# Macaron block: routed-expert feed-forward, differential attention with rotary embedding, second feed-forward

A Trainium2 kernel in raw Bass, and a series of changes to it. Each change is traced through the code, then its result is given.

The kernel runs three layer norms, a mixture-of-experts feed-forward, differential attention with rotary embedding, and a second feed-forward over 1024 rows held as eight tiles of 128 partitions. The tensor engine does transposes and matmuls into eight PSUM banks, the Vector and Scalar engines evacuate them, Pool does padding, splitting and indirect gathers and scatters, and the sync queue issues most of the plain loads and stores. Each engine has its own instruction stream, and explicit semaphores with running counts order every access that crosses engines. Attention is a software pipeline over 32 groups, eight per batch, in which Pool prepares padded operands three groups ahead in rings of eight and four slots. Routed tiles pass through a DRAM slot buffer in loops whose trip count is read at run time.

## The inputs

The reference program's inputs, by name, type and shape:

~~~text
L0_attn_x: float32 [4, 256, 256]
L0_attn_Wq: float32 [256, 256]
L0_attn_Wk: float32 [256, 128]
L0_attn_Wv: float32 [256, 128]
L0_attn_Wo: float32 [256, 256]
L0_attn_lam_q1: float32 [8]
L0_attn_lam_k1: float32 [8]
L0_attn_lam_q2: float32 [8]
L0_attn_lam_k2: float32 [8]
L0_attn_g: float32 [16]
L0_ffn_router_w: float32 [8, 256]
L0_ffn_gate_up_proj: float32 [8, 256, 1024]
L0_ffn_down_proj: float32 [8, 512, 256]
L0_ffn_shared_gate_w: float32 [256, 512]
L0_ffn_shared_up_w: float32 [256, 512]
L0_ffn_shared_down_w: float32 [512, 256]
~~~

## The kernel

This version passes the check below. Parts that the changes do not touch are left out, as marked.

~~~python
from contextlib import ExitStack
import math
import concourse.bass as bass
from concourse import mybir
ALU = mybir.AluOpType
ACT = mybir.ActivationFunctionType
AX_X = mybir.AxisListType.X
F32 = mybir.dt.float32
F32R = mybir.dt.float32r
BF16 = mybir.dt.bfloat16
I32 = mybir.dt.int32
U32 = mybir.dt.uint32
P = 128
BATCH, SEQ, DIM = 4, 256, 256
TILES = BATCH * SEQ // P
HALVES = SEQ // P
KC = DIM // P
EXPERTS, INNER = 8, 512
SHARED = EXPERTS
FC = INNER // P
ROUTED_MAX = TILES + EXPERTS - 1
ROUTED_SLOTS = ROUTED_MAX + 1
HEADS, KV_HEADS = 16, 8
QSUB, KSUB = 2 * HEADS, 2 * KV_HEADS
HD = DIM // HEADS // 2
VD = 2 * HD
SLOT = 32
GROUPS = QSUB // 4
SPAN = 3 * P
LN_EPS, RMS_EPS = 1e-5, 1e-6
LAMBDA_INIT = 0.8 - 0.6 * math.exp(-0.3 * 12)
ALL_GROUPS = BATCH * GROUPS
LAG_B, LAG_PV, LAG_DIF, LAG_SUM, AHEAD = 2, 3, 4, 5, 3
FIRST = 5
RING, RING_T = 8, 4
SET_OF = {("A", 0): 0, ("A", 1): 1, ("B", 0): 0, ("B", 1): 2}
ROWS_A, ROWS_B = 3 * HD, 3 * HD + 2
TURNS = TILES // 2
LESS = (0, 1, TILES, TILES + 1)
N_CONST = 16
N_SMALL, N_LATE = 2, 5 + P // VD
WARM_UP = (3, 1, 1, 1, 1, 1, 0)
QK_LIMIT = 2.0 ** 60
N_QKV = DIM + 2 * KV_HEADS * VD
def bass_macaron(nc, x_in, wq, wk, wv, wo, lam_q1, lam_k1, lam_q2, lam_k2, g, router_t, gate_up,
                 down, sh_gate, sh_up, sh_down, ident_in, tables_in, rope_in, out):
    x_rows = x_in.rearrange("b (i p) d -> (b i p) d", p=P)
    out_rows = out.rearrange("b (i p) d -> (b i p) d", p=P)
    with ExitStack() as ctx:
        def sb(name, shape, dt=F32):
            return ctx.enter_context(nc.sbuf_tensor(name, shape, dt))
        def sem(name):
            return ctx.enter_context(nc.semaphore(name))
        w_gu = sb("w_gu", [P, EXPERTS + 1, KC, 2 * INNER])
        w_dn = sb("w_dn", [P, EXPERTS + 1, FC, DIM])
        w_qkv = sb("w_qkv", [P, KC, N_QKV])
        w_o = sb("w_o", [P, KC, DIM])
        w_rt = sb("w_rt", [P, KC, EXPERTS])
# ... lines 59 to 117 left out
        rot_sin = probs[:, 0:2, 1, :].rearrange("p a (n d) -> p a n d", d=HD)
        q_pad = sb("q_pad", [P, RING, HALVES, 4, SLOT], F32R)
        k_pad = sb("k_pad", [P, RING_T, HALVES, 4, SLOT], F32R)
        ident_r = sb("ident_r", [P, P], F32R)
        qk_t = sb("qk_t", [P, RING_T, 2, SEQ], F32R)
        qm_t = sb("qm_t", [P, 2, SEQ], F32R)
        blk_max = sb("blk_max", [P, 4 * RING_T, 4])
        neg_max = sb("neg_max", [P, HALVES, 4 * RING_T])
        o_t = x_t[:].rearrange("p c t -> p (c t)")
        o_inv = sb("o_inv", [P, HALVES, 4])
        o_sc = sb("o_sc", [P, 2, HALVES, 4, VD])
        o_sq = sb("o_sq", [P, 2, HALVES, 2, VD])
        o_ms = sb("o_ms", [P, TILES * HEADS])
        o_me = sb("o_me", [P, TILES * HEADS])
        o_rs = sb("o_rs", [P, TILES * HEADS])
        attn = moved
        ps = ctx.enter_context(nc.psum_tensor("ps", [P, 8, 512], F32))
        B_GATE, B_UP, B_HT, B_XT, B_Y, B_LOGIT, B_RANK, B_COUNT = range(8)
        B_TURN = (B_HT, B_XT)
        B_MISC, B_O = 6, 7
        slots = nc.dram_tensor("slots", (ROUTED_SLOTS * P, DIM), F32).ap()
        s_x = [sem(f"x_loaded_{f}") for f in range(TURNS)]
        s_gathered = [sem(f"gathered_{j}") for j in range(TILES)]
        s_ident = sem("identity_loaded")
        s_small = sem("small_loaded")
        s_late = sem("attention_vectors_loaded")
        s_wsh = sem("shared_weights_loaded")
        s_wex = sem("expert_weights_loaded")
        s_watt = sem("attention_weights_loaded")
        s_tables = sem("tables_ready")
        s_const = sem("pool_constants")
        s_zero = sem("slots_zeroed")
        s_lam = sem("lambda_steps")
# ... lines 151 to 200 left out
        class Chain:
            def __init__(self, eng, s, base=0, passed=None):
                self.eng, self.s, self.base, self.passed, self.n = eng, s, base, passed, 0
            def step(self, ins):
                self.n += 1
                ins.then_inc(self.s, 1)
                self.eng.wait_ge(self.s, self.base + self.n)
                if self.passed is not None:
                    self.eng.sem_inc(self.passed, 1)
        def one(t, j):
            return t[:, bass.ds(j, 1), :].rearrange("p a d -> p (a d)")
        def rows_of(t, b, g, cols):
            return t[:, bass.ds((b + g // GROUPS) * HALVES, HALVES), cols]
        def attention_steps(eng, step, before_loop=None, after_scores=None):
            for u in range(FIRST):
                step(0, u)
            if before_loop is not None:
                before_loop()
            with eng.Fori(0, BATCH - 1) as b:
                for u in range(FIRST, FIRST + GROUPS):
                    step(b, u)
            for u in range(FIRST + (BATCH - 1) * GROUPS, ALL_GROUPS + LAG_SUM):
                step(0, u)
                if u == ALL_GROUPS + LAG_B - 1 and after_scores is not None:
                    after_scores()
        def tile_count(eng, less=0):
            at = LESS.index(less)
            return eng.value_load(n_tiles[0:1, at:at + 1], min_val=2 * TILES - less,
                                  max_val=TILES + ROUTED_MAX - less)
        @block.sync
        def _(sp):
            sp.dma_start(ident[:], ident_in).then_inc(s_ident, 16)
            for f in range(TURNS):
                sp.dma_start(x_res[:, 2 * f:2 * f + 2, :], x_rows[2 * f * P:2 * (f + 1) * P, :]
                             .rearrange("(j p) d -> p j d", p=P)).then_inc(s_x[f], 16)
            sp.dma_start(w_rt[:], router_t.rearrange("(c p) e -> p c e", p=P)).then_inc(s_small, 16)
            sp.dma_start(work[:, 0, :], tables_in.rearrange("p n m -> p (n m)")).then_inc(s_small, 16)
            sp.wait_ge(s_const, 1)
            sp.wait_ge(s_wsh, 16 * 3)
            sp.dma_start(slots.rearrange("(i p) d -> p i d", p=P),
                         zero_row[:].unsqueeze(1).to_broadcast([P, ROUTED_SLOTS, DIM]))\
                .then_inc(s_zero, 16)
            for e in range(EXPERTS):
                sp.dma_start(w_gu[:, e], gate_up[e].rearrange("(c p) f -> p c f", p=P))\
                    .then_inc(s_wex, 16)
                sp.dma_start(w_dn[:, e], down[e].rearrange("(c p) d -> p c d", p=P))\
                    .then_inc(s_wex, 16)
            for w, at in ((wq, 0), (wk, DIM), (wv, DIM + KV_HEADS * VD)):
                sp.dma_start(w_qkv[:, :, at:at + w.shape[1]], w.rearrange("(c p) n -> p c n", p=P))\
                    .then_inc(s_watt, 16)
            sp.dma_start(w_o[:], wo.rearrange("(c p) n -> p c n", p=P)).then_inc(s_watt, 16)
            sp.dma_start(rope[:], rope_in.rearrange("(i p) a d -> p i a d", p=P)).then_inc(s_late, 16)
            for n, v in enumerate((lam_q1, lam_k1, lam_q2, lam_k2)):
                sp.dma_start(lam_in[:, n, :], v.rearrange("(a d) -> a d", a=1).to_broadcast([P, HD]))\
                    .then_inc(s_late, 16)
            for h in range(P // VD):
                sp.dma_start(g_col[h * VD:(h + 1) * VD, :], g.rearrange("(d a) -> d a", a=1))\
                    .then_inc(s_late, 16)
            for k in range(2):
                s = ffn[k]
                sp.wait_ge(s["scattered"], 16 * TILES)
                sp.wait_ge(s["plan_ready"], 2)
                routed, last = tile_count(sp, TILES), tile_count(sp, TILES + 1)
                sp.dma_start(x_tile[:], slots[0:P, :]).then_inc(s["tile_loaded"], 16)
                sp.wait_ge(s["tile_turned"], 1)
                sp.dma_start(x_tile[:], slots[P:2 * P, :]).then_inc(s["tile_loaded"], 16)
                with sp.Fori(1, routed) as r:
                    sp.wait_ge(s["tile_turned"], r + 1)
                    sp.dma_start(x_tile[:], slots[bass.ds((r + 1) * P, P), :])\
                        .then_inc(s["tile_loaded"], 16)
                    sp.wait_ge(s["y_ready"], r + TILES)
                    sp.dma_start(slots[bass.ds((r - 1) * P, P), :], y_tile[:])\
                        .then_inc(s["y_stored"], 16)
                sp.wait_ge(s["y_ready"], routed + TILES)
                sp.dma_start(slots[bass.ds(last * P, P), :], y_tile[:])\
                    .then_inc(s["y_stored"], 16)
            with sp.Fori(0, TILES) as j:
                sp.wait_ge(s_res, 2 * TILES + j + 1)
                sp.dma_start(out_rows[bass.ds(j * P, P), :], one(x_res, j)).then_inc(s_out, 16)
            sp.wait_ge(s_out, 16 * TILES)
        @block.gpsimd
        def _(pool):
            chain = Chain(pool, s_pool)
            pool.memset(zero_row[:], 0.0).then_inc(s_const, 1)
            pool.memset(ones_b[:], 1.0).then_inc(s_const, 1)
            pool.memset(ones8[:], 1.0).then_inc(s_const, 1)
            pool.memset(minus_half[:], -0.5).then_inc(s_const, 1)
            pool.iota(iota8[:], [[1, EXPERTS]], base=-EXPERTS, channel_multiplier=0,
                      allow_small_or_imprecise_dtypes=True).then_inc(s_const, 1)
            pool.iota(steps[:], [[1, ROUTED_MAX + 1]], base=0, channel_multiplier=0,
                      allow_small_or_imprecise_dtypes=True).then_inc(s_const, 1)
            pool.iota(steps_128[:], [[P, TILES]], base=0, channel_multiplier=0,
                      allow_small_or_imprecise_dtypes=True).then_inc(s_const, 1)
            pool.memset(blk_max[:, :, 0:1], 3e38).then_inc(s_const, 1)
            for at, less in enumerate(LESS):
                pool.memset(n_base[:, at:at + 1], float(TILES - less)).then_inc(s_const, 1)
            pool.memset(k_pad[:].bitcast(F32), 1.0).then_inc(s_const, 1)
            pool.memset(q_pad[:].bitcast(F32), 0.0).then_inc(s_const, 1)
            pool.memset(v_pad[:], 0.0).then_inc(s_const, 1)
            pool.wait_ge(s_const, N_CONST - 1)
            pool.memset(v_pad[:, :, :, VD:VD + 1], 1.0).then_inc(s_const, 1)
            pool.wait_ge(s_const, N_CONST)
            def loop_wait(s, value):
                pool.wait_ge(s, value)
                pool.sem_inc(s_passed, 1)
            def rstd_of(n, j):
                pool.wait_ge(s_mv, n * TILES + j + 1)
                chain.step(pool.tensor_scalar(var_eps[:, j:j + 1], mean_var[:, j, 1:2], LN_EPS, None,
                                              ALU.add))
                pool.tensor_tensor(rstd[:, j:j + 1], var_eps[:, j:j + 1], minus_half[:], ALU.pow)\
                    .then_inc(s_rstd, 1)
            def route(k):
                s = ffn[k]
                pool.wait_ge(s["score_ready"], 1)
                for j in range(TILES):
                    pool.tensor_tensor(moved[:, j, :], xn[:, j, :],
                                       score[:, j:j + 1].to_broadcast([P, DIM]), ALU.mult)\
                        .then_inc(s["scaled_ready"], 1)
                pool.wait_ge(s["pos_ready"], 1)
                pool.wait_ge(s["scaled_ready"], TILES)
                if k == 0:
                    pool.wait_ge(s_zero, 16)
                for j in range(TILES):
                    pool.indirect_dma_start(
                        out=slots, out_offset=bass.IndirectOffsetOnAxis(ap=pos_u[:, j:j + 1], axis=0),
                        in_=moved[:, j, :], in_offset=None).then_inc(s["scattered"], 16)
                pool.wait_ge(s["plan_ready"], 2)
                routed = tile_count(pool, TILES)
                pool.wait_ge(s["scattered"], 16 * TILES)
                loop_wait(s["y_stored"], routed * 16)
                behind = 4
                for j in range(TILES + behind * (k == 0)):
                    if j < TILES:
                        pool.indirect_dma_start(
                            out=moved[:, j, :], out_offset=None, in_=slots,
                            in_offset=bass.IndirectOffsetOnAxis(ap=pos_u[:, j:j + 1], axis=0))\
                            .then_inc(s_gathered[j], 16)
                    if k == 0 and j >= behind:
                        rstd_of(1, j - behind)
            def split(b, g):
                r = g % RING
                qd = slice(4 * (g % GROUPS) * HD, (4 * (g % GROUPS) + 4) * HD)
                q = rows_of(xn, b, g, qd).rearrange("p i (n d) -> p i n d", d=HD)
                k = rows_of(k_all, b, g, qd).rearrange("p i (n d) -> p i n d", d=HD)
                if g >= RING:
                    loop_wait(s_pv, b * GROUPS + g - RING + 1)
                vd = slice(g % GROUPS * VD, (g % GROUPS + 1) * VD)
                pool.tensor_copy(v_pad[:, r, :, 0:VD], rows_of(v_all, b, g, vd)).then_inc(s_hi, 1)
                for at in (0, 2):
                    pool.tensor_copy(q_pad[:, r, :, :, at * HD:(at + 1) * HD], q).then_inc(s_hi, 1)
                for at in (0, 1):
                    pool.tensor_copy(k_pad[:, g % RING_T, :, :, at * HD:(at + 1) * HD], k).then_inc(s_hi, 1)
                loop_wait(s_hi, (b * GROUPS + g + 1) * 5)
                pool.tensor_tensor(q_pad[:, r, :, :, HD:2 * HD], q,
                                   q_pad[:, r, :, :, 0:HD].bitcast(F32), ALU.subtract).then_inc(s_pad, 1)
                pool.tensor_tensor(k_pad[:, g % RING_T, :, :, 2 * HD:3 * HD], k,
                                   k_pad[:, g % RING_T, :, :, 0:HD].bitcast(F32), ALU.subtract).then_inc(s_pad, 1)
            def rotary():
                pool.wait_ge(s_late, 16 * N_LATE)
                low, high = slice(0, HD // 2), slice(HD // 2, HD)
                for j in range(TILES):
                    if j in (3, 5, 7):
                        pool.wait_ge(s_rot, 2 * HALVES)
                        pool.wait_ge(s_vall, HALVES)
                        split(0, (j - 3) // 2)
                    sin = rope[:, j % HALVES, 1:2, :]
                    pool.wait_ge(s_clamp, j + 1)
                    if j >= 2:
                        pool.wait_ge(s_rot, 2 * (j - 1))
                    for to, frm in ((low, high), (high, low)):
                        pool.tensor_tensor(rot_sin[:, j % 2, :, to], qk_in[:, j % 2, :, frm],
                                           sin[:, :, to].to_broadcast([P, QSUB + KSUB, HD // 2]),
                                           ALU.mult).then_inc(s_sin, 1)
            def split_max(b, g):
# ... lines 375 to 390 left out
            def attention(b, u):
                if 0 <= u - LAG_DIF < ALL_GROUPS:
                    difference(b, u - LAG_DIF)
                if u + AHEAD < ALL_GROUPS:
                    split(b, u + AHEAD)
                if u < ALL_GROUPS:
                    split_max(b, u)
            for j in range(TILES):
                rstd_of(0, j)
            route(0)
            rotary()
            pool.wait_ge(s_rot, 2 * TILES)
            pool.wait_ge(s_vall, TILES)
            attention_steps(pool, attention)
            for j in range(TILES):
                rstd_of(2, j)
            route(1)
        @block.vector
        def _(dve):
            chain = Chain(dve, s_dve)
            def layernorm(n, arrive):
                for u in range(TILES + 4):
                    if u < TILES:
                        arrive(u)
                    j = u - 1
                    if 0 <= j < TILES:
                        if n > 0:
                            dve.wait_ge(s_res, n * TILES + j + 1 - TILES)
                        dve.bn_stats(stats[:, j, :], x_res[:, j, :]).then_inc(s_stat, 1)
                    j = u - 2
                    if 0 <= j < TILES:
                        dve.wait_ge(s_stat, n * TILES + j + 1)
                        dve.bn_aggr(mean_var[:, j, :], stats[:, j, :]).then_inc(s_mv, 1)
                    j = u - 4
                    if 0 <= j < TILES:
                        dve.wait_ge(s_rstd, n * TILES + j + 1)
                        dve.tensor_scalar(xn[:, j, :], x_res[:, j, :], mean_var[:, j, 0:1],
                                          rstd[:, j:j + 1], ALU.subtract, ALU.mult).then_inc(s_xn, 1)
            def loaded(j):
                if j % 2 == 0:
                    dve.wait_ge(s_x[j // 2], 16)
            def add_routed(k):
                def arrive(j):
                    dve.wait_ge(s_gathered[j], 16 * (k + 1))
                    dve.scalar_tensor_tensor(x_res[:, j, :], moved[:, j, :], 0.5, x_res[:, j, :],
                                             ALU.mult, ALU.add).then_inc(s_res, 1)
                return arrive
            def add_projected(j):
                dve.wait_ge(s_proj, j + 1)
                dve.tensor_tensor(x_res[:, j, :], x_res[:, j, :], ps[:, j % 2, 0:DIM], ALU.add)\
                    .then_inc(s_res, 1)
# ... lines 442 to 481 left out
            def experts(k):
                s = ffn[k]
                def shared_x(i, x):
                    dve.wait_ge(s["gate_up_done"], i)
                    dve.tensor_copy(x_t[:].rearrange("p c t -> p (c t)"), x).then_inc(s["tile_t_ready"], 1)
                def turned(i):
                    dve.wait_ge(s["tile_turned"], i - (TILES - 1))
                    dve.wait_ge(s["gate_up_done"], i)
                    dve.tensor_copy(x_t[:], ps[:, B_XT, 0:DIM].rearrange("p (c t) -> p c t", t=P))\
                        .then_inc(s["tile_t_ready"], 1)
                def hidden(i):
                    dve.wait_ge(s["silu_done"], i + 1)
                    dve.wait_ge(s["hidden_turned"], i)
                    dve.tensor_tensor(hid, act_g, ps[:, B_UP, :], ALU.mult)\
                        .then_inc(s["hidden_ready"], 1)
                def add_shared(i, x):
                    dve.wait_ge(s["y_done"], i + 1)
                    dve.scalar_tensor_tensor(x, ps[:, B_Y, 0:DIM], 0.5, x, ALU.mult, ALU.add)\
                        .then_inc(s["y_ready"], 1)
                def copy_routed(i):
                    dve.wait_ge(s["y_done"], i + 1)
                    dve.tensor_copy(y_tile[:], ps[:, B_Y, 0:DIM]).then_inc(s["y_ready"], 1)
                dve.wait_ge(s_turned, (1, 4)[k] * TURNS)
                xs = xn_t[:].rearrange("p t c m -> p t (c m)")
                dve.tensor_copy(x_t[:].rearrange("p c t -> p (c t)"), xs[:, 0, :])\
                    .then_inc(s["tile_t_ready"], 1)
                shared_x(1, xs[:, 1, :])
                hidden(0)
                choose(k)
                shared_x(2, xs[:, 2, :])
                hidden(1)
                add_shared(0, x_res[:, 0, :])
                plan(k)
                with dve.Fori(2, TILES - 1) as i:
                    shared_x(i + 1, one(xs, i + 1))
                    hidden(i)
                    add_shared(i - 1, one(x_res, i - 1))
                turned(TILES)
                hidden(TILES - 1)
                add_shared(TILES - 2, x_res[:, TILES - 2, :])
                turned(TILES + 1)
                hidden(TILES)
                add_shared(TILES - 1, x_res[:, TILES - 1, :])
                n = tile_count(dve)
                turned(TILES + 2)
                hidden(TILES + 1)
                copy_routed(TILES)
                with dve.Fori(TILES + 2, n) as i:
                    turned(i + 1)
                    hidden(i)
                    dve.wait_ge(s["y_stored"], (i - (TILES + 1)) * 16)
                    copy_routed(i - 1)
                dve.wait_ge(s["y_stored"], tile_count(dve, TILES + 1) * 16)
                dve.wait_ge(s["y_done"], n)
                dve.tensor_copy(y_tile[:], ps[:, B_Y, 0:DIM]).then_inc(s["y_ready"], 1)
            def rotary():
                def add(j):
                    dve.wait_ge(s_cos, j + 1)
                    dve.wait_ge(s_sin, 2 * (j + 1))
                    dve.tensor_tensor(q_all[:, j], rot_cos[:, j % 2, 0:QSUB], rot_sin[:, j % 2, 0:QSUB],
                                      ALU.add).then_inc(s_rot, 1)
                    twice = [P, KSUB, 2, HD]
                    dve.tensor_tensor(k_all[:, j].rearrange("p (n u d) -> p n u d", u=2, d=HD),
                                      rot_cos[:, j % 2, QSUB:].unsqueeze(2).to_broadcast(twice),
                                      rot_sin[:, j % 2, QSUB:].unsqueeze(2).to_broadcast(twice),
                                      ALU.add).then_inc(s_rot, 1)
                for j in range(TILES):
                    dve.wait_ge(s_qkv, j + 1)
                    if j >= 2:
                        dve.wait_ge(s_sin, 2 * (j - 1))
                    dve.tensor_scalar(qk_in[:, j % 2].rearrange("p n d -> p (n d)"), ps[:, j % 2, 0:SPAN],
                                      QK_LIMIT, -QK_LIMIT, ALU.min, ALU.max).then_inc(s_clamp, 1)
                    if j >= 1:
                        add(j - 1)
                    dve.wait_ge(s_clamp, j + 1)
                    dve.tensor_tensor(rot_cos[:, j % 2], qk_in[:, j % 2],
                                      rope[:, j % HALVES, 0:1, :].to_broadcast([P, QSUB + KSUB, HD]),
                                      ALU.mult).then_inc(s_cos, 1)
                add(TILES - 1)
            def row_max(b, g):
                m = 4 * (g % RING_T)
                for h in range(2):
                    st = SET_OF["A", h]
                    dve.wait_ge(s_ascore, (b * GROUPS + g) * 2 + h + 1)
                    dve.tensor_reduce(blk_max[:, m + 2 * h:m + 2 * h + 2, 1:4],
                                      ps[:, 2 * st:2 * st + 2, 0:SPAN].rearrange("p a (c k) -> p a c k", k=P),
                                      AX_X, ALU.max, negate=True).then_inc(s_max, 1)
                dve.wait_ge(s_max, (b * GROUPS + g) * 2 + 2)
# ... lines 570 to 597 left out
            def normalise(part):
                tiles = (range(0, TILES - HALVES), range(TILES - HALVES, TILES))[part]
                n = slice(tiles[0] * HEADS, (tiles[-1] + 1) * HEADS)
                dve.wait_ge(s_ms, (tiles[-1] + 1) * GROUPS // HALVES)
                dve.tensor_scalar(o_me[:, n], o_ms[:, n], 1.0 / VD, RMS_EPS, ALU.mult, ALU.add)\
                    .then_inc(s_mean, 1)
                dve.wait_ge(s_root, part + 1)
                chain.step(dve.reciprocal(o_rs[:, n], o_me[:, n]))
                for j in tiles:
                    o = attn[:, j, :].rearrange("p (n d) -> p n d", d=VD)
                    dve.tensor_tensor(o, o, o_rs[:, j * HEADS:(j + 1) * HEADS].unsqueeze(2)
                                      .to_broadcast([P, HEADS, VD]), ALU.mult).then_inc(s_attn, 1)
            dve.memset(tile_expert[:, 0:TILES], SHARED).then_inc(s_dve, 1)
            chain.n += 1
            layernorm(0, loaded)
            dve.wait_ge(s_const, N_CONST)
            dve.wait_ge(s_small, 16 * N_SMALL)
            dve.tensor_copy(tables[:].rearrange("p n m -> p (n m)"), work[:, 0, :]).then_inc(s_tables, 1)
            dve.tensor_copy(ident_r[:], ident[:]).then_inc(s_tables, 1)
            experts(0)
            dve.wait_ge(s_late, 16 * N_LATE)
            pairs = lam_in[:].rearrange("p (n two) d -> p n two d", two=2)
            chain.step(dve.tensor_tensor(lam_pr[:], pairs[:, :, 0, :], pairs[:, :, 1, :], ALU.mult))
            dve.tensor_reduce(lam_s[:], lam_pr[:], AX_X, ALU.add).then_inc(s_lam, 1)
            dve.wait_ge(s_watt, 16 * 4)
            dve.tensor_scalar(w_o[:], w_o[:], g_col[:], 1.0 - LAMBDA_INIT, ALU.mult, ALU.mult)\
                .then_inc(s_wo, 1)
            dve.wait_ge(s_lame, 1)
            chain.step(dve.scalar_tensor_tensor(neg_lam[:], lam_e[:, 1:2], -LAMBDA_INIT, lam_e[:, 0:1],
                                                ALU.add, ALU.subtract))
            layernorm(1, add_routed(0))
            rotary()
            attention_steps(dve, attention, after_scores=lambda: normalise(0))
            normalise(1)
            layernorm(2, add_projected)
            experts(1)
            for j in range(TILES):
                add_routed(1)(j)
        @block.scalar
        def _(act):
# ... lines 638 to 642 left out
            act.dma_start(w_dn[:, SHARED], sh_down.rearrange("(c p) d -> p c d", p=P)).then_inc(s_wsh, 16)
            def turned(n, fills=range(TURNS)):
                for f in fills:
                    act.wait_ge(s_turn, n * TURNS + f + 1)
                    act.activation(xn_t[:, 2 * f:2 * f + 2].rearrange("p a c t -> p (a c t)"),
                                   ps[:, B_TURN[f % 2], :], ACT.Copy).then_inc(s_turned, 1)
            def experts(k):
                s = ffn[k]
                def tile(i):
                    act.wait_ge(s["gate_up_done"], i + 1)
                    act.wait_ge(s["hidden_ready"], i)
                    act.activation(act_g, ps[:, B_GATE, :], ACT.Silu).then_inc(s["silu_done"], 1)
                    act.wait_ge(s["hidden_turned"], i + 1)
                    act.wait_ge(s["y_done"], i)
                    act.activation(hid_t.rearrange("p c t -> p (c t)"), ps[:, B_HT, :], ACT.Copy)\
                        .then_inc(s["hidden_t_ready"], 1)
                tile(0)
                act.wait_ge(s["top_ready"], 1)
                act.activation(score[:], top[:], ACT.Sigmoid).then_inc(s["score_ready"], 1)
                tile(1)
                with act.Fori(2, TILES) as i:
                    tile(i)
                act.wait_ge(s["plan_ready"], 2)
                n = tile_count(act)
                with act.Fori(TILES, n) as i:
                    tile(i)
            def copy_v():
                for j in range(TILES):
                    act.wait_ge(s_clamp, j + 1)
                    act.activation(v_all[:, j, :],
                                   ps[:, j % 2, SPAN:N_QKV],
                                   ACT.Copy).then_inc(s_vall, 1)
            def roots(part):
                n = (slice(0, (TILES - HALVES) * HEADS), slice((TILES - HALVES) * HEADS, None))[part]
                act.wait_ge(s_mean, part + 1)
                act.activation(o_me[:, n], o_me[:, n], ACT.Sqrt).then_inc(s_root, 1)
            def copy_qk(b, g):
                act.wait_ge(s_fill, b * GROUPS + g + 1)
                act.activation(qk_t[:, g % RING_T].rearrange("p a t -> p (a t)"), ps[:, B_MISC, :], ACT.Copy)\
                    .then_inc(s_filc, 1)
            def copy_qm(b, g):
                act.wait_ge(s_qm, b * GROUPS + g + 1)
                act.activation(qm_t[:, g % 2, :], ps[:, B_MISC, 0:SEQ], ACT.Copy).then_inc(s_qmc, 1)
            def copy_o(b, g):
                act.wait_ge(s_pv, b * GROUPS + g + 1)
                act.activation(o_t, ps[:, B_O, 0:SEQ], ACT.Copy).then_inc(s_oc, 1)
# ... lines 689 to 713 left out
            roots(1)
            turned(2, range(TURNS - 1, TURNS))
            turned(3)
            experts(1)
        @block.tensor
        def _(pe):
            def turn(n, src, ready, fills=range(TURNS)):
                for f in fills:
                    ready(f)
                    if n * TURNS + f >= 2:
                        pe.wait_ge(s_turned, n * TURNS + f - 1)
                    for m in range(2 * KC):
                        j, c = 2 * f + m // KC, m % KC
                        ins = pe.transpose(ps[:, B_TURN[f % 2], m * P:(m + 1) * P],
                                           src[:, j, c * P:(c + 1) * P], ident[:])
                    ins.then_inc(s_turn, 1)
            def ln_ready(n):
                return lambda f: pe.wait_ge(s_xn, n * TILES + 2 * f + 2)
            def logits(k):
                s = ffn[k]
                if k == 0:
                    pe.wait_ge(s_small, 16 * N_SMALL)
                for j in range(TILES):
                    for c in range(KC):
                        ins = pe.matmul(ps[:, B_LOGIT, j * EXPERTS:(j + 1) * EXPERTS], xn_t[:, j, c, :],
                                        w_rt[:, c, :], start=(c == 0), stop=(c == KC - 1))
                ins.then_inc(s["logits_done"], 1)
            def ranks(k):
                s = ffn[k]
                if k == 0:
                    pe.wait_ge(s_const, N_CONST)
                    pe.wait_ge(s_tables, 2)
                pe.wait_ge(s["onehot_ready"], 1)
                for d in range(TILES):
                    pe.matmul(ps[:, B_RANK, d * EXPERTS:TILES * EXPERTS], before if d == 0 else ones_b[:],
                              onehot_b[:, 0:TILES - d].rearrange("p t e -> p (t e)"),
                              start=(d == 0), stop=(d == TILES - 1), skip_group_check=True)
                for j in range(TILES):
                    ins = pe.matmul(ps[:, B_COUNT, 0:EXPERTS], ones_b[:], onehot_b[:, j, :],
                                    start=(j == 0), stop=(j == TILES - 1))
                ins.then_inc(s["ranks_done"], 1)
            def experts(k):
                s = ffn[k]
                def turn_x(i):
                    pe.wait_ge(s["tile_loaded"], (i - (TILES - 1)) * 16)
                    pe.wait_ge(s["tile_t_ready"], i)
                    for c in range(KC):
                        ins = pe.transpose(ps[:, B_XT, c * P:(c + 1) * P], x_tile[:, c * P:(c + 1) * P],
                                           ident[:])
                    ins.then_inc(s["tile_turned"], 1)
                def gate_up_of(i, w):
                    pe.wait_ge(s["tile_t_ready"], i + 1)
                    pe.wait_ge(s["hidden_ready"], i)
                    for h, bank in enumerate((B_GATE, B_UP)):
                        for c in range(KC):
                            ins = pe.matmul(ps[:, bank, :], x_t[:, c, :], w(c, h),
                                            start=(c == 0), stop=(c == KC - 1))
                    ins.then_inc(s["gate_up_done"], 1)
                def turn_hidden(i):
                    pe.wait_ge(s["hidden_ready"], i + 1)
                    pe.wait_ge(s["hidden_t_ready"], i)
                    for c in range(FC):
                        ins = pe.transpose(ps[:, B_HT, c * P:(c + 1) * P], hid[:, c * P:(c + 1) * P],
                                           ident[:])
                    ins.then_inc(s["hidden_turned"], 1)
                def down_of(i, w):
                    pe.wait_ge(s["hidden_t_ready"], i + 1)
                    pe.wait_ge(s["y_ready"], i)
                    for c in range(FC):
                        ins = pe.matmul(ps[:, B_Y, 0:DIM], hid_t[:, c, :], w(c),
                                        start=(c == 0), stop=(c == FC - 1))
                    ins.then_inc(s["y_done"], 1)
                def shared_gu(c, h):
                    return w_gu[:, SHARED, c, h * INNER:(h + 1) * INNER]
                def shared_dn(c):
                    return w_dn[:, SHARED, c, :]
                def gu(e):
                    return lambda c, h: w_gu[:, bass.ds(e, 1), c, h * INNER:(h + 1) * INNER]\
                        .rearrange("p a n -> p (a n)")
                def dn(e):
                    return lambda c: w_dn[:, bass.ds(e, 1), c, :].rearrange("p a n -> p (a n)")
                if k == 0:
                    pe.wait_ge(s_wsh, 16 * 3)
                pe.wait_ge(s_turned, (1, 4)[k] * TURNS)
                gate_up_of(0, shared_gu)
                logits(k)
# ... lines 800 to 810 left out
                    shared_tile(i)
                shared_tile(TILES - 1, last=True)
                pe.wait_ge(s["plan_ready"], 2)
                if k == 0:
                    pe.wait_ge(s_wex, 16 * 2 * EXPERTS)
                n = tile_count(pe)
                e_before, e_now, e_next = (pe.alloc_register(f"expert_{name}_{k}")
                                           for name in ("before", "now", "next"))
                pe.reg_mov(e_before, SHARED)
                pe.reg_load(e_next, tile_expert[0:1, TILES:TILES + 1])
                with pe.Fori(TILES, n) as i:
                    pe.reg_mov(e_now, e_next)
                    gate_up_of(i, gu(pe.snap(e_now, min_val=0, max_val=EXPERTS)))
                    pe.reg_load(e_next, tile_expert[0:1, bass.ds(i + 1, 1)])
                    turn_x(i + 1)
                    down_of(i - 1, dn(pe.snap(e_before, min_val=0, max_val=EXPERTS)))
                    pe.reg_mov(e_before, e_now)
                    turn_hidden(i)
                down_of(tile_count(pe, 1), dn(pe.snap(e_before, min_val=0, max_val=EXPERTS)))
            def qkv():
                pe.wait_ge(s_watt, 16 * 4)
                for j in range(TILES):
                    pe.wait_ge(s_turned, TURNS + j // 2 + 1)
                    if j >= 2:
                        pe.wait_ge(s_vall, j - 1)
                    for c in range(KC):
                        ins = pe.matmul(ps[:, j % 2, :], xn_t[:, j, c, :], w_qkv[:, c, :],
                                        start=(c == 0), stop=(c == KC - 1))
                    ins.then_inc(s_qkv, 1)
            def scores(b, kind, g, h):
                st = SET_OF[kind, h]
                mask = mask_ts if kind == "A" else mask_st
                for m in range(2):
                    bank = ps[:, 2 * st + m, :]
                    pe.matmul(bank.rearrange("p (a c) -> p a c", a=2)[:, :, 0:P], ident_b,
                              mask.unsqueeze(1).to_broadcast([P, 2, P]), start=True, stop=False,
                              skip_group_check=True)
                for part in range(2):
                    for m in range(2):
                        r = SLOT * (2 * h + m)
                        bank = ps[:, 2 * st + m, :]
                        if kind == "A":
                            rows = slice(r, r + ROWS_A)
                            w = qk_t[rows, g % RING_T, 0, part * P:(part + 1) * P]
                            x = qk_t[rows, g % RING_T, 1, 0:(part + 1) * P]
                            o = bank[:, 0:P] if part == 0 else bank[:, P:SPAN]
                        else:
                            rows = slice(r, r + ROWS_B)
                            w = qk_t[rows, g % RING_T, 1, part * P:(part + 1) * P]
                            x = qm_t[rows, g % 2, part * P:SEQ]
                            o = bank[:, 0:SEQ] if part == 0 else bank[:, SEQ:SPAN]
                        ins = pe.matmul(o, w, x, start=False, stop=True, skip_group_check=True)
                ins.then_inc(s_ascore if kind == "A" else s_bscore, 1)
            def turn_pads(g, keys):
                for i in range(HALVES):
# ... lines 866 to 871 left out
            def turn_qk(b, g):
                pe.wait_ge(s_pad, (b * GROUPS + g + 1) * 2)
                if g >= 1:
                    pe.wait_ge(s_filc, b * GROUPS + g)
                turn_pads(g, 0)
                turn_pads(g, 1).then_inc(s_fill, 1)
            def p_v(b, g):
# ... lines 879 to 881 left out
                for i in range(HALVES):
                    for r in range(4):
                        pr = probs[:, (2 * g + r // 2) % 4, r % 2, :]
                        ins = pe.matmul(ps[SLOT * r:SLOT * (r + 1), B_O, i * P:SEQ], v_pad[:, g % RING, i, :],
                                        pr[:, 0:SEQ] if i == 0 else pr[:, SEQ:SPAN],
                                        start=(i == 0), stop=(i == 1), skip_group_check=True)
                ins.then_inc(s_pv, 1)
            def turn_o(b, g):
                pe.wait_ge(s_oc, b * GROUPS + g + 1)
                for i in range(HALVES):
                    ins = pe.transpose(ps[:, B_O, SEQ + i * P:SEQ + (i + 1) * P], o_t[:, i * P:(i + 1) * P],
                                       ident[:])
                ins.then_inc(s_ot, 1)
            def attention(b, u):
                g_b, g_pv = u - LAG_B, u - LAG_PV
# ... lines 897 to 931 left out
            def full_clock(n):
                for _ in range(n):
                    pe.matmul(ps[:, 2 * SET_OF["A", 0], :], ident[:], w_gu[:, SHARED, 0, 0:INNER],
                              start=True, stop=True)
            def turn_attn(fills):
                turn(2, attn, lambda f: pe.wait_ge(s_attn, 2 * f + 2), fills)
            def project(tiles):
                pe.wait_ge(s_wo, 1)
                for j in tiles:
                    pe.wait_ge(s_turned, 2 * TURNS + j // 2 + 1)
                    if j >= 2:
                        pe.wait_ge(s_res, TILES + j - 1)
                    for c in range(KC):
                        ins = pe.matmul(ps[:, j % 2, 0:DIM], xn_t[:, j, c, :], w_o[:, c, :],
                                        start=(c == 0), stop=(c == KC - 1))
                    ins.then_inc(s_proj, 1)
            pe.wait_ge(s_ident, 16)
            turn(0, xn, ln_ready(0))
            experts(0)
            turn(1, xn, ln_ready(1))
            qkv()
            pe.wait_ge(s_vall, TILES)
            full_clock(WARM_UP[0])
            turn_qk(0, 0)
            turn_qk(0, 1)
            attention_steps(pe, attention)
            turn_attn(range(TURNS - 1))
            project(range(0, TILES - HALVES))
            turn_attn(range(TURNS - 1, TURNS))
            project(range(TILES - HALVES, TILES))
            turn(3, xn, ln_ready(2))
            experts(1)
_INS = ["L0_attn_x", "L0_attn_Wq", "L0_attn_Wk", "L0_attn_Wv", "L0_attn_Wo", "L0_attn_lam_q1",
# ... lines 965 to 979 left out
def kernel(**inputs):
# ... lines 981 to 989 left out
    for name, a in given.items():
        a = _np.ascontiguousarray(a)
        arrays[f"in_{name}_dram"] = a
        args.append(nc.dram_tensor(f"in_{name}_dram", a.shape, _mybir.dt.from_np(a.dtype), kind="ExternalInput").ap())
    args.append(nc.dram_tensor("out_0_dram", (BATCH, SEQ, DIM), F32, kind="ExternalOutput").ap())
# ... lines 995 to 998 left out
~~~

## The check

Each version is built for the chip and then run in the instruction-level simulator with its race detector on. The run must end, and the outputs must be finite and agree with the reference within bounds. A version can fail by a data race (a PSUM bank conflict among them), a semaphore race, a deadlock, NaN or inf, wrong values, a read of memory that it has not written, or a refusal by the build. The simulator fills memory that was never written with NaN and refuses most reads of bytes that still belong to an earlier tile.

## Change 1, to the kernel above

~~~diff
--- before.py
+++ after.py
@@ -361,7 +361,6 @@
                 for j in range(TILES):
                     if j in (3, 5, 7):
                         pool.wait_ge(s_rot, 2 * HALVES)
-                        pool.wait_ge(s_vall, HALVES)
                         split(0, (j - 3) // 2)
                     sin = rope[:, j % HALVES, 1:2, :]
                     pool.wait_ge(s_clamp, j + 1)
~~~

The change removes the `s_vall` wait that Pool makes in `rotary` before the early `split` calls, leaving the `s_rot` wait in front of them. Two things are to be checked: whether `xn` and `k_all` hold the rotated rows of the first two tiles when `split` reads them, and whether the `v_all` rows copied into `v_pad` are ordered after ACT's `copy_v`.

`split(0, 0)` runs at `j = 3`, and `rows_of` picks tiles 0 and 1. In DVE's `rotary`, `add(j)` writes `q_all[:, j]` and `k_all[:, j]`, each with one `s_rot` increment. The remaining wait, `pool.wait_ge(s_rot, 2 * HALVES)`, asks for 4, so both writes of `add(0)` and `add(1)` are finished and the query and key reads are ordered.

`v_all[:, j, :]` is written on ACT by `copy_v`, which waits `act.wait_ge(s_clamp, j + 1)` and increments `s_vall`. `add` waits only on `s_cos` and `s_sin`. The one path to `copy_v` is `pe.wait_ge(s_vall, j - 1)` in `qkv`: `add(1)` follows the clamp of tile 2, that clamp needs `s_qkv` at 3, and tile 2's matmuls need `s_vall` at 1. Pool's last `s_clamp` wait, 3 at `j = 2`, gives the same bound.

Pool therefore knows that `copy_v` has finished tile 0 and knows nothing of tile 1. The copy into `v_pad` reads `v_all` tile 1 with no order against ACT's write.

Verdict: it fails with a data race.

Result: the version failed with a data race.

~~~text
RaceCondition: Single-core race (core 0)
READ(v_all) without proper synchronization with prior op WRITE(v_all) which is Activation instruction #55, but this READ is only synchronized with Activation instructions through #54.
Prior Instruction I-2159 : ACT Activation wait:S[qk_clamped]>=2 out=[dt.float32@v_all_set+128:[[1024, 128], [1, 128]]] in=[dt.float32@ps_set+896:[[4096, 128], [1, 128]], 0, 1, 0] func=ActivationFunctionType.Copy  update:S[v_copied]++1
Current Instruction I-414 :  PL TensorCopy wait:S[qk_rotated]>=4 out=[dt.float32@v_pad_set:[[512, 128], [32, 2], [1, 16]]] in=[dt.float32@v_all_set:[[1024, 128], [128, 2], [1, 16]]]  update:S[qk_high_parts]++1
~~~

## Change 2, to the kernel above

~~~diff
--- before.py
+++ after.py
@@ -361,7 +361,6 @@
                 for j in range(TILES):
                     if j in (3, 5, 7):
                         pool.wait_ge(s_rot, 2 * HALVES)
-                        pool.wait_ge(s_vall, HALVES)
                         split(0, (j - 3) // 2)
                     sin = rope[:, j % HALVES, 1:2, :]
                     pool.wait_ge(s_clamp, j + 1)
@@ -400,7 +399,6 @@
             route(0)
             rotary()
             pool.wait_ge(s_rot, 2 * TILES)
-            pool.wait_ge(s_vall, TILES)
             attention_steps(pool, attention)
             for j in range(TILES):
                 rstd_of(2, j)
~~~

The change removes both of Pool's waits on `s_vall`, the one before the early `split` calls in `rotary` and the one before `attention_steps`. Two things are to be checked: whether the early `split` calls read `v_all` only after `copy_v` has written those rows, and whether every `split` inside `attention_steps` is ordered after the `copy_v` of its batch.

The call `split(0, 0)` stands at `j = 3`, in front of that iteration's `pool.wait_ge(s_clamp, j + 1)`. Its first `tensor_copy` reads `v_all` tiles 0 and 1, which `copy_v` writes one tile at a time. Pool has passed `s_rot` at 4 and `s_clamp` at 3. Both lead back to tile 2's `qkv`, whose `pe.wait_ge(s_vall, j - 1)` is a count of 1. That covers the copy of tile 0. The copy of tile 1 starts on `s_clamp` at 2, and nothing Pool waited for follows it, so its write and Pool's read are unordered.

Inside `attention_steps`, `split(0, 3)` to `split(0, 7)` read tiles 0 and 1 after `pool.wait_ge(s_rot, 2 * TILES)`. That 16 includes `add(7)`, behind tile 7's `qkv`, which waited for `s_vall` at 6. Calls with `g` from 8 to 15 wait for `s_pv` of at least 1, and `p_v` comes after the tensor engine's `pe.wait_ge(s_vall, TILES)`. This place holds, and the race stays at the first early call.

Verdict: it fails with a data race.

Result: the version failed with a data race.

~~~text
RaceCondition: Single-core race (core 0)
READ(v_all) without proper synchronization with prior op WRITE(v_all) which is Activation instruction #55, but this READ is only synchronized with Activation instructions through #54.
Prior Instruction I-2158 : ACT Activation wait:S[qk_clamped]>=2 out=[dt.float32@v_all_set+128:[[1024, 128], [1, 128]]] in=[dt.float32@ps_set+896:[[4096, 128], [1, 128]], 0, 1, 0] func=ActivationFunctionType.Copy  update:S[v_copied]++1
Current Instruction I-414 :  PL TensorCopy wait:S[qk_rotated]>=4 out=[dt.float32@v_pad_set:[[512, 128], [32, 2], [1, 16]]] in=[dt.float32@v_all_set:[[1024, 128], [128, 2], [1, 16]]]  update:S[qk_high_parts]++1
~~~

## Change 3, to the kernel above

~~~diff
--- before.py
+++ after.py
@@ -740,9 +740,6 @@
                 ins.then_inc(s["logits_done"], 1)
             def ranks(k):
                 s = ffn[k]
-                if k == 0:
-                    pe.wait_ge(s_const, N_CONST)
-                    pe.wait_ge(s_tables, 2)
                 pe.wait_ge(s["onehot_ready"], 1)
                 for d in range(TILES):
                     pe.matmul(ps[:, B_RANK, d * EXPERTS:TILES * EXPERTS], before if d == 0 else ones_b[:],
~~~

The change removes the tensor engine's first-pass waits on `s_const` and `s_tables` from `ranks`, leaving the wait on `onehot_ready`. Two things are to be checked: whether `onehot_ready` reaching 1 implies that `ones_b` and `before` are already written, and whether the tensor engine's later reads of `ident_r`, `ident_b` and the masks remain ordered after the writes that `s_tables` counts.

Pool's memset of `ones_b` is one of the 16 increments of `s_const`. The two writes that `s_tables` counts are DVE's copies into `tables` and `ident_r`. DVE passes `dve.wait_ge(s_const, N_CONST)`, issues both copies, and then enters `experts(0)`, where its copy into `x_t` raises `tile_t_ready` to 1. Everything the tensor engine issues up to `logits(0)` is printed, and `ranks` is not in it. There `gate_up_of(0, shared_gu)` already waits `pe.wait_ge(s["tile_t_ready"], i + 1)`, a count of 1.

The Trainium skill's page "PSUM — Partial Sum Buffer" gives the Vector queue as strict FIFO and an engine-attached increment as a sign of completion. The `x_t` copy's increment thus follows both table copies, and DVE's own wait puts it after `ones_b`. The tensor engine enters `ranks` with all three written, whatever `onehot_ready` adds.

The reads of `ident_r`, `ident_b` and the masks belong to attention, which follows `experts(0)` in the tensor engine's program. They stand behind the same `tile_t_ready` wait, so they remain ordered.

Verdict: it passes the check.

Result: the version passed the check.

## Change 4, to the kernel above

~~~diff
--- before.py
+++ after.py
@@ -39,7 +39,7 @@
 LESS = (0, 1, TILES, TILES + 1)
 N_CONST = 16
 N_SMALL, N_LATE = 2, 5 + P // VD
-WARM_UP = (3, 1, 1, 1, 1, 1, 0)
+WARM_UP = (3, 1, 1, 1, 1, 1)
 QK_LIMIT = 2.0 ** 60
 N_QKV = DIM + 2 * KV_HEADS * VD
 def bass_macaron(nc, x_in, wq, wk, wv, wo, lam_q1, lam_k1, lam_q2, lam_k2, g, router_t, gate_up,
@@ -134,6 +134,7 @@
         ps = ctx.enter_context(nc.psum_tensor("ps", [P, 8, 512], F32))
         B_GATE, B_UP, B_HT, B_XT, B_Y, B_LOGIT, B_RANK, B_COUNT = range(8)
         B_TURN = (B_HT, B_XT)
+        QKV_BANKS = (0, 1, 4, 5, 6, 7)
         B_MISC, B_O = 6, 7
         slots = nc.dram_tensor("slots", (ROUTED_SLOTS * P, DIM), F32).ap()
         s_x = [sem(f"x_loaded_{f}") for f in range(TURNS)]
@@ -223,6 +224,8 @@
                 step(0, u)
                 if u == ALL_GROUPS + LAG_B - 1 and after_scores is not None:
                     after_scores()
+        def qkv_bank(j):
+            return QKV_BANKS[j % len(QKV_BANKS)]
         def tile_count(eng, less=0):
             at = LESS.index(less)
             return eng.value_load(n_tiles[0:1, at:at + 1], min_val=2 * TILES - less,
@@ -328,7 +331,7 @@
                 routed = tile_count(pool, TILES)
                 pool.wait_ge(s["scattered"], 16 * TILES)
                 loop_wait(s["y_stored"], routed * 16)
-                behind = 4
+                behind = 3
                 for j in range(TILES + behind * (k == 0)):
                     if j < TILES:
                         pool.indirect_dma_start(
@@ -359,10 +362,10 @@
                 pool.wait_ge(s_late, 16 * N_LATE)
                 low, high = slice(0, HD // 2), slice(HD // 2, HD)
                 for j in range(TILES):
-                    if j in (3, 5, 7):
+                    if j in (5, 7):
                         pool.wait_ge(s_rot, 2 * HALVES)
                         pool.wait_ge(s_vall, HALVES)
-                        split(0, (j - 3) // 2)
+                        split(0, (j - 5) // 2)
                     sin = rope[:, j % HALVES, 1:2, :]
                     pool.wait_ge(s_clamp, j + 1)
                     if j >= 2:
@@ -399,6 +402,7 @@
                 rstd_of(0, j)
             route(0)
             rotary()
+            split(0, AHEAD - 1)
             pool.wait_ge(s_rot, 2 * TILES)
             pool.wait_ge(s_vall, TILES)
             attention_steps(pool, attention)
@@ -409,7 +413,7 @@
         def _(dve):
             chain = Chain(dve, s_dve)
             def layernorm(n, arrive):
-                for u in range(TILES + 4):
+                for u in range(TILES + 3):
                     if u < TILES:
                         arrive(u)
                     j = u - 1
@@ -421,7 +425,7 @@
                     if 0 <= j < TILES:
                         dve.wait_ge(s_stat, n * TILES + j + 1)
                         dve.bn_aggr(mean_var[:, j, :], stats[:, j, :]).then_inc(s_mv, 1)
-                    j = u - 4
+                    j = u - 3
                     if 0 <= j < TILES:
                         dve.wait_ge(s_rstd, n * TILES + j + 1)
                         dve.tensor_scalar(xn[:, j, :], x_res[:, j, :], mean_var[:, j, 0:1],
@@ -549,7 +553,7 @@
                     dve.wait_ge(s_qkv, j + 1)
                     if j >= 2:
                         dve.wait_ge(s_sin, 2 * (j - 1))
-                    dve.tensor_scalar(qk_in[:, j % 2].rearrange("p n d -> p (n d)"), ps[:, j % 2, 0:SPAN],
+                    dve.tensor_scalar(qk_in[:, j % 2].rearrange("p n d -> p (n d)"), ps[:, qkv_bank(j), 0:SPAN],
                                       QK_LIMIT, -QK_LIMIT, ALU.min, ALU.max).then_inc(s_clamp, 1)
                     if j >= 1:
                         add(j - 1)
@@ -670,7 +674,7 @@
                 for j in range(TILES):
                     act.wait_ge(s_clamp, j + 1)
                     act.activation(v_all[:, j, :],
-                                   ps[:, j % 2, SPAN:N_QKV],
+                                   ps[:, qkv_bank(j), SPAN:N_QKV],
                                    ACT.Copy).then_inc(s_vall, 1)
             def roots(part):
                 n = (slice(0, (TILES - HALVES) * HEADS), slice((TILES - HALVES) * HEADS, None))[part]
@@ -817,24 +821,23 @@
                 e_before, e_now, e_next = (pe.alloc_register(f"expert_{name}_{k}")
                                            for name in ("before", "now", "next"))
                 pe.reg_mov(e_before, SHARED)
-                pe.reg_load(e_next, tile_expert[0:1, TILES:TILES + 1])
+                pe.reg_load(e_now, tile_expert[0:1, TILES:TILES + 1])
                 with pe.Fori(TILES, n) as i:
-                    pe.reg_mov(e_now, e_next)
                     gate_up_of(i, gu(pe.snap(e_now, min_val=0, max_val=EXPERTS)))
                     pe.reg_load(e_next, tile_expert[0:1, bass.ds(i + 1, 1)])
                     turn_x(i + 1)
                     down_of(i - 1, dn(pe.snap(e_before, min_val=0, max_val=EXPERTS)))
                     pe.reg_mov(e_before, e_now)
+                    pe.reg_mov(e_now, e_next)
                     turn_hidden(i)
                 down_of(tile_count(pe, 1), dn(pe.snap(e_before, min_val=0, max_val=EXPERTS)))
-            def qkv():
-                pe.wait_ge(s_watt, 16 * 4)
-                for j in range(TILES):
-                    pe.wait_ge(s_turned, TURNS + j // 2 + 1)
-                    if j >= 2:
-                        pe.wait_ge(s_vall, j - 1)
+            def qkv(f):
+                for j in (2 * f, 2 * f + 1):
+                    pe.wait_ge(s_turned, TURNS + f + 1)
+                    if j >= len(QKV_BANKS):
+                        pe.wait_ge(s_vall, j - len(QKV_BANKS) + 1)
                     for c in range(KC):
-                        ins = pe.matmul(ps[:, j % 2, :], xn_t[:, j, c, :], w_qkv[:, c, :],
+                        ins = pe.matmul(ps[:, qkv_bank(j), :], xn_t[:, j, c, :], w_qkv[:, c, :],
                                         start=(c == 0), stop=(c == KC - 1))
                     ins.then_inc(s_qkv, 1)
             def scores(b, kind, g, h):
@@ -948,8 +951,10 @@
             pe.wait_ge(s_ident, 16)
             turn(0, xn, ln_ready(0))
             experts(0)
-            turn(1, xn, ln_ready(1))
-            qkv()
+            pe.wait_ge(s_watt, 16 * 4)
+            for f in range(TURNS):
+                turn(1, xn, ln_ready(1), (f,))
+                qkv(f)
             pe.wait_ge(s_vall, TILES)
             full_clock(WARM_UP[0])
             turn_qk(0, 0)
~~~

The change spreads `qkv` over six PSUM banks, interleaves it with `turn(1)`, shortens the `layernorm` and gather lags, and rearranges early `split` calls and expert registers. Two things are to be checked: whether each bank in `QKV_BANKS` has no pending access when `qkv` writes it, and whether the waits among `turn`, `turned`, `qkv` and `copy_v` can all be met in the new order.

In `experts(0)` ACT reads PSUM banks 0 and 2, and the other PSUM reads are DVE's. `qkv(0)` follows `turn(1, xn, ln_ready(1), (f,))`, which waits for `s_xn` at 10. DVE raises that in `layernorm(1, add_routed(0))`, after its whole `experts(0)`; the `y_done` wait for `n` there covers ACT's last copy. Tiles 0 to 5 then take banks 0, 1, 4, 5, 6, 7 once. Tiles 6 and 7 return to banks 0 and 1 and wait for `s_vall` at 1 and 2. `copy_v` itself waits on `s_clamp`, so both readers are done. `turn` keeps to banks 2 and 3.

`turn(1)` needs only `s_xn` and `s_turned`, and `qkv(f)` up to `f = 2` needs only `s_turned` at 5 to 7. The first `s_vall` wait is in `qkv(3)`, behind the fourth `turn`, so ACT can finish `turned(1)` before `copy_v`.

With `behind = 3`, gather `j` follows `rstd_of(1, j - 4)`, whose `bn_aggr` DVE issues in round `j - 2`. The `xn` write of round `u` needs `rstd` of tile `u - 3`, which Pool issues right after gather `u`. No circle forms.

Verdict: it passes the check.

Result: the version passed the check.

## Change 5, on top of change 4

~~~diff
--- before.py
+++ after.py
@@ -413,7 +413,7 @@
         def _(dve):
             chain = Chain(dve, s_dve)
             def layernorm(n, arrive):
-                for u in range(TILES + 3):
+                for u in range(TILES + 4):
                     if u < TILES:
                         arrive(u)
                     j = u - 1
@@ -425,7 +425,7 @@
                     if 0 <= j < TILES:
                         dve.wait_ge(s_stat, n * TILES + j + 1)
                         dve.bn_aggr(mean_var[:, j, :], stats[:, j, :]).then_inc(s_mv, 1)
-                    j = u - 3
+                    j = u - 4
                     if 0 <= j < TILES:
                         dve.wait_ge(s_rstd, n * TILES + j + 1)
                         dve.tensor_scalar(xn[:, j, :], x_res[:, j, :], mean_var[:, j, 0:1],
@@ -553,7 +553,7 @@
                     dve.wait_ge(s_qkv, j + 1)
                     if j >= 2:
                         dve.wait_ge(s_sin, 2 * (j - 1))
-                    dve.tensor_scalar(qk_in[:, j % 2].rearrange("p n d -> p (n d)"), ps[:, qkv_bank(j), 0:SPAN],
+                    dve.tensor_scalar(qk_in[:, j % 2].rearrange("p n d -> p (n d)"), ps[:, j % 2, 0:SPAN],
                                       QK_LIMIT, -QK_LIMIT, ALU.min, ALU.max).then_inc(s_clamp, 1)
                     if j >= 1:
                         add(j - 1)
~~~

The change sets the last stage of `layernorm` back to a lag of four tiles and makes the clamp in the Vector engine's `rotary` read bank `j % 2`. Two things are to be checked: whether `layernorm` and Pool's `rstd_of` with `behind = 3` can always meet each other's waits, and whether the clamp reads the bank that `qkv` filled for tile `j`.

Pool in `route(0)` issues gather `j` and then `rstd_of(1, j - 3)`. DVE in round `u` waits for gather `u`, then issues `bn_aggr` for tile `u - 2` and the `xn` write for tile `u - 4`. Gather `u` follows `rstd_of(1, u - 4)`, whose `bn_aggr` was issued in round `u - 2`; the `xn` write needs that same `rstd`. Twelve rounds finish eight tiles, so these waits are met.

`qkv` puts tiles 0 to 5 in banks 0, 1, 4, 5, 6, 7, but the clamps of tiles 2 and 4 now read bank 0. `copy_v` of tile 0 reads bank 0 too, behind `s_clamp` at 1, which is the clamp of tile 0 only. DVE reaches tile 4 on `s_qkv` at 5 and `s_sin` at 6, and `qkv` waits on `s_vall` only from tile 6.

Nothing orders the two reads of bank 0, and the Trainium skill's PSUM page counts read against read as a collision. Tiles 2 to 5 also take another tile's data, which shows only in the final comparison.

Verdict: it fails with a data race.

Result: the version failed with a data race.

~~~text
PsumBankConflict: PSUM bank conflict (core 0): Activation READ(ps) and the earlier DVE READ(ps) both use PSUM bank 0, partitions 0-31, and nothing orders them: the earlier instruction is DVE instruction #157 and engine Activation is only synchronized with DVE instructions through #143. Two engines may not access one 2048-byte PSUM bank within the same 32-partition quadrant at the same time, reads included and whether or not their bytes overlap (here partitions 0-127 on DVE and 0-127 on Activation): the bank is one single-ported RAM per partition and the hardware does not arbitrate. On trn2 the NEFF runs to completion and NRT reports TRAINIUM_NC_ERROR_TYPE_PSUM_COLLISION (NRT_EXEC_COMPLETED_WITH_ERR, code 1004), a colliding read can return corrupted data and a colliding Activation or DVE write is mostly dropped; measured for every pairing of a PE write, an Activation read or write and a DVE read or write in one block, clean across quadrants and across banks. Order the two with a semaphore wait, or put them on different banks. (neuron-cc's scheduler fences such pairs, in a pass concourse does not run; Tile serializes the accesses to each PSUM bank.)
[cut]
~~~

## Change 6, to the kernel above

~~~diff
--- before.py
+++ after.py
@@ -400,7 +400,6 @@
             route(0)
             rotary()
             pool.wait_ge(s_rot, 2 * TILES)
-            pool.wait_ge(s_vall, TILES)
             attention_steps(pool, attention)
             for j in range(TILES):
                 rstd_of(2, j)
~~~

The change removes Pool's wait for `s_vall` to reach `TILES` between `rotary` and `attention_steps`. Two things are to be checked: whether the `split` calls with `g` below `RING` read only `v_all` rows that an earlier `s_vall` wait covers, and whether the `s_pv` wait in later `split` calls implies that `copy_v` has finished the rows they read.

The calls with `g` below 8 are the early `split(0, 0)` to `split(0, 2)` and, for `u` from 0 to 4, `split(0, 3)` to `split(0, 7)`. All have `b = 0` and `g // GROUPS = 0`, so `rows_of` picks tiles 0 and 1. At `j = 3` in `rotary` Pool has passed `pool.wait_ge(s_vall, HALVES)`, a count of 2. `copy_v` increments once per tile in order, so 2 means that tiles 0 and 1 are written before any of these reads.

In the `Fori`, `b` runs 0 to 2 and `g` runs 8 to 15, so the rows are those of batch `b + 1`. `g >= RING` holds, and each call makes `loop_wait(s_pv, b * GROUPS + g - RING + 1)`, at least 1. `s_pv` is raised by the matmuls of `p_v`. On the tensor engine `pe.wait_ge(s_vall, TILES)` stands before `attention_steps(pe, attention)`, and no `p_v` is called ahead of it. The first `s_pv` increment therefore follows all eight copies. In the closing steps `u + AHEAD` starts at 32, so no `split` remains.

Verdict: it passes the check.

Result: the version passed the check.
